# Two-layer graph attention over an adjacency matrix, with a general fallback

A Trainium2 kernel in raw Bass, and a series of changes to it. Each change is traced through the code, then its result is given.

The sync queue streams each adjacency tile as two halves through the four slots of `adj_sb`, and the Scalar engine casts each half into `sign` in two quarters while summing `true_degree`. The Vector engine takes edge lists out of the packed words with `max` and `match_replace`, and TensorE turns each list into chunks, in which the Vector engine picks the source rows. GpSimd gathers those rows from the node table, after which the Vector and Scalar engines form leaky scores and exponentials, and the weighted sums are normalised and added to the old node values. In this main part, the order between engines, and between dependent Vector instructions, rests on semaphore counts worked out in Python, from the turn, list or node index or from a running step count. A final block under `use_general` recomputes the result by a general path when a range, degree or capacity flag is set.

## The inputs

The reference program's inputs, by name, type and shape:

~~~text
x: float32 [8192, 128]
adj: int32 [8192, 8192]
L0_gnn_W: float32 [128, 128]
L0_gnn_b_W: float32 [128]
L0_gnn_a_vec: float32 [256]
L0_gnn_b_a: float32 [1]
L1_gnn_W_w: float32 [128, 128]
L1_gnn_W_b: float32 [128]
L1_gnn_a: float32 [256, 1]
~~~

## The kernel

This version passes the check below. Parts that the changes do not touch are left out, as marked.

~~~python
import concourse.bass as bass
from concourse import mybir
from contextlib import ExitStack
import math
NODES = 8192
DIM = 128
LAYERS = 2
EPS = 1e-5
TILE = 128
TILES = NODES // TILE
ONE, POS_T, NEG_S = DIM, DIM + 1, DIM + 2
EXT = DIM + 3
TABLE = DIM + 2
LEAK = 0.2
NO_EDGE = 9e15
MAX_T, MAX_S, MAX_W, MAX_B = 16.0, 32.0, 1.0, 128.0
LIMITS = [MAX_W, MAX_B, MAX_S, MAX_T]
PLANES = 8
WORDS = NODES // PLANES
BANK = 512
QUARTERS = 4
QCOLS = NODES // QUARTERS
HALVES = 2
HCOLS = NODES // HALVES
ADJ_SLOTS = 4
ROW_C, OFF_C, END_C, SEL_C = 0, 1, 2, 3
EDGES_PER_ROW = 4
MARGIN = 4.0
LIST_SLOTS = 4
WEIGHT_SLOTS = 8
EXT_SLOTS = 4
X_SLOTS = 3
X_GROUP = 4
X_GROUPS = TILES // X_GROUP
NODE_ROUNDS = 7
class EdgeList:
    def __init__(self, ident, tile, part, parts, cap, groups, chunks, base):
        self.id, self.tile, self.part, self.parts = ident, tile, part, parts
        self.cap, self.groups, self.chunks, self.base = cap, groups, chunks, base
        self.order = None
        self.first = None
# ... lines 42 to 53 left out
LISTS, CHUNKS = plan_lists()
EDGE_SLOTS = 0
for _e in LISTS:
    _e.first, EDGE_SLOTS = EDGE_SLOTS, EDGE_SLOTS + _e.cap
OF_TILE = [[e for e in LISTS if e.tile == t] for t in range(TILES)]
MAX_CHUNKS = max(e.chunks for e in LISTS)
MAX_CAP = max(e.cap for e in LISTS)
MAX_PICKS = max(e.cap * e.chunks for e in LISTS)
class Unit:
    def __init__(self, tile, lists, first, last):
        self.tile, self.lists, self.first, self.last = tile, lists, first, last
# ... lines 65 to 107 left out
ORDER, EXTRACT, UNITS, SUMS, ROUNDS = plan_rounds()
TURN_0 = ORDER.index(0)
SUM_ORDER = [[u for k in range(ROUNDS) for u in SUMS.get(k, [])], UNITS]
FIRST_UNIT = [0, len(UNITS)]
U_OF = [{id(u): n for n, u in enumerate(us)} for us in SUM_ORDER]
FINISHED = [[u.tile for u in us if u.last] for us in SUM_ORDER]
F_OF = [{t: n for n, t in enumerate(ts)} for ts in FINISHED]
G_OF = []
# ... lines 116 to 121 left out
        for _e in _u.lists:
            _done += _e.chunks
            _slots[G_OF[_l][_e.id] % LIST_SLOTS] += _e.chunks
            SUMMED[_l][_e.id] = _done
            GATHERED[_l][_e.id] = _slots[G_OF[_l][_e.id] % LIST_SLOTS]
IN_ORDER = [[e for u in us for e in u.lists] for us in SUM_ORDER]
BY_G = IN_ORDER[0] + IN_ORDER[1]
KEPT = [sum(not e.groups and e.order <= n for e in LISTS) for n in range(len(LISTS))]
PARTIAL_OF = [{id(u): sum(not (v.first and v.last) for v in SUM_ORDER[l][:n]) + l * len(OF_TILE[0])
               for n, u in enumerate(SUM_ORDER[l])} for l in range(LAYERS)]
NODES_OF_ROUND = [list(range(TILES * k // NODE_ROUNDS, TILES * (k + 1) // NODE_ROUNDS)) for k in range(NODE_ROUNDS)]
def gat_kernel(nc, x, adj, w_0, b_w_0, a_vec_0, b_a_0, w_1, b_w_1, a_1, out):
    F32, F16, BF16, I8, I32, FP8 = (mybir.dt.float32, mybir.dt.float16, mybir.dt.bfloat16, mybir.dt.int8, mybir.dt.int32,
                                     mybir.dt.float8e4)
    ALU, ACT, AX = mybir.AluOpType, mybir.ActivationFunctionType, mybir.AxisListType
    ds = bass.ds
    table = [nc.dram_tensor(f"node_table_{l}", (NODES, TABLE), F32, kind="Internal").ap() for l in range(LAYERS)]
    st_dram = [nc.dram_tensor(f"t_and_neg_s_{l}", (2, NODES), F32, kind="Internal").ap() for l in range(LAYERS)]
    x1_dram = nc.dram_tensor("x_after_layer_0", (NODES, DIM), F32, kind="Internal").ap()
    with ExitStack() as ctx:
        def sb(name, shape, dt):
            return ctx.enter_context(nc.sbuf_tensor(name, shape, dt))
        def ps(name, cols=BANK):
            return ctx.enter_context(nc.psum_tensor(name, [128, cols], F32))
        def sem(name):
            return ctx.enter_context(nc.semaphore(name))
        adj_sb = sb("adj_sb", [128, ADJ_SLOTS, HCOLS], I32)
        sign_bytes, gathered_bytes = 2 * NODES, LIST_SLOTS * MAX_CHUNKS * TABLE * 4
        work = sb("work", [128, sign_bytes + gathered_bytes], FP8)
        sign = work[:, 0:sign_bytes].rearrange("p (s c) -> p s c", s=2)
        gathered = work[:, sign_bytes:sign_bytes + gathered_bytes].bitcast(F32).rearrange("p (s c d) -> p s c d", s=LIST_SLOTS, d=TABLE)
        member = sb("member", [128, CHUNKS * TILE], FP8)
        x_in = sb("x_in", [128, X_SLOTS, X_GROUP, DIM], F32)
        words_0 = sb("words_0", [128, WORDS], F32)
        slots = sb("slots", [128, 2, 8 * 16], F32)
        slots_b = sb("slots_b", [128, 2, 8 * 16], F32)
        found = sb("found", [128, 2, MAX_CAP], F32)
        found_i = sb("found_i", [128, 2, MAX_CAP], I32)
        word_i = sb("word_i", [128, 2, MAX_CAP], I32)
        bits = sb("bits", [128, 2, MAX_CAP * PLANES], I32)
        column = sb("column", [128, 2, MAX_CAP * PLANES], F32)
        keys = sb("keys", [128, 2, MAX_CAP * PLANES], F32)
        keys_b = column
        row_list = sb("row_list", [128, 2, 2 + MAX_CAP], F32)
        is_edge = sb("is_edge", [128, EDGE_SLOTS], I8)
        list_hi = sb("list_hi", [128, 2, SEL_C + MAX_CAP], BF16)
        list_lo = sb("list_lo", [128, 2, SEL_C + MAX_CAP], BF16)
        begun = sb("begun", [128, 2, MAX_CHUNKS * TILE], FP8)
        rank = sb("rank", [128, 2, MAX_CHUNKS], F32)
        at_rank = sb("at_rank", [128, 2, MAX_PICKS], F32)
        chosen_sum = sb("chosen_sum", [128, 2, MAX_CHUNKS], F32)
        source = sb("source", [128, CHUNKS], I32)
        row_of = sb("row_of", [128, CHUNKS], F32)
        degree = sb("degree", [128, len(LISTS)], F32)
        tile_degree = sb("tile_degree", [128, 2, 1], F32)
        true_degree = sb("true_degree", [128, QUARTERS * TILES], F32)
        overfull = sb("overfull", [128, len(LISTS)], F32)
# ... lines 179 to 200 left out
        ident = sb("ident", [128, 128], F32)
        ident_h = sb("ident_h", [128, PLANES, 128], F16)
        averager = sb("averager", [128, 128], F32)
        minus_half = sb("minus_half", [128, 1], F32)
# ... lines 205 to 257 left out
        N_CONST = 25 + PLANES
        x_src = [x, x1_dram]
        x_dst = [x1_dram, out]
        units_in = [SUMS, {k: [u] for k, u in enumerate(UNITS)}]
        def tiles_of(units):
            return [u.tile for u in units if u.last]
        def lists_of(units):
            return [e for u in units for e in u.lists]
        def finish_index(l, t):
            return TILES * l + F_OF[l][t]
        def node_index(l, t):
            return t if l == 0 else TILES + F_OF[0][t]
        def x_of(m):
            return x_in[:, (m // X_GROUP) % X_SLOTS, m % X_GROUP, :] if m < TILES else x_new[:, (m - TILES) % 4, :]
        def load_x_old(eng, l, t):
            n = finish_index(l, t)
            if n >= 4:
                eng.wait_ge(x_done, n - 3)
            if l:
                m = F_OF[0][t]
                eng.wait_ge(x_stored[m % 4], 16 * (m // 4 + 1))
            eng.dma_start(x_old[:, n % 4, :], x_src[l][t * TILE:(t + 1) * TILE, :]).then_inc(x_old_loaded[n % 4], 16)
        def store_x_new(eng, l, t):
            n = finish_index(l, t)
            eng.wait_ge(x_done, n + 1)
            eng.dma_start(x_dst[l][t * TILE:(t + 1) * TILE, :], x_new[:, n % 4, :]).then_inc(x_stored[n % 4], 16)
        def store_table(eng, l, t):
            m = node_index(l, t)
            eng.wait_ge(ext_done, m + 1)
            eng.dma_start(table[l][t * TILE:(t + 1) * TILE, :], ext[:, m % EXT_SLOTS, 0:TABLE]).then_inc(table_stored[m % EXT_SLOTS], 16)
        def wait_table(eng, l):
            for p in range(EXT_SLOTS):
                eng.wait_ge(table_stored[p], 16 * TILES // EXT_SLOTS * (l + 1))
# ... lines 291 to 293 left out
        def _(sp):
            sp.dma_start(w_raw[0][:], w_0).then_inc(weights_loaded, 16)
            sp.dma_start(w_raw[1][:], w_1).then_inc(weights_loaded, 16)
            x_tiles = x.rearrange("(t m) d -> m t d", m=TILE)
            for g in range(X_SLOTS):
                sp.dma_start(x_in[:, g, :, :], x_tiles[:, X_GROUP * g:X_GROUP * (g + 1), :]).then_inc(x_loaded[g], 16)
            with nc.allow_non_contiguous_dma(reason="weight vectors onto partitions, once"):
                sp.dma_start(a_raw[0][:], a_vec_0.rearrange("(c p) -> p c", p=DIM)).then_inc(weights_loaded, 16)
                sp.dma_start(a_raw[1][:], a_1.rearrange("(c p) o -> p (c o)", p=DIM)).then_inc(weights_loaded, 16)
                sp.dma_start(b_raw[0][:], b_w_0.rearrange("(p o) -> p o", o=1)).then_inc(weights_loaded, 16)
                sp.dma_start(b_raw[1][:], b_w_1.rearrange("(p o) -> p o", o=1)).then_inc(weights_loaded, 16)
                sp.dma_start(b_a_sb[:], b_a_0.partition_broadcast(128)).then_inc(weights_loaded, 16)
            for k, t in enumerate(ORDER):
                for h in range(HALVES):
                    n = HALVES * k + h
                    if n >= ADJ_SLOTS:
                        sp.wait_ge(cast_done, QUARTERS // HALVES * (n - ADJ_SLOTS + 1))
                    sp.dma_start(adj_sb[:, n % ADJ_SLOTS, :], adj[t * TILE:(t + 1) * TILE, HCOLS * h:HCOLS * (h + 1)]) \
                      .then_inc(adj_loaded[n % ADJ_SLOTS], 16)
            for t in FINISHED[1][:3]:
                load_x_old(sp, 1, t)
            for i, t in enumerate(FINISHED[1]):
                if i + 3 < TILES:
                    load_x_old(sp, 1, FINISHED[1][i + 3])
                store_x_new(sp, 1, t)
            for p in range(4):
                sp.wait_ge(x_stored[p], 16 * TILES // 4 * 2)
        @block.gpsimd
        def _(pool):
            pool.memset(minus_half[:], -0.5).then_inc(constants, 1)
            pool.memset(averager[:], 1.0 / NODES).then_inc(constants, 1)
            pool.memset(ident[:], 0.0).then_inc(constants, 1)
# ... lines 326 to 329 left out
            pool.affine_select(out=ident[:], in_=ident[:], compare_op=ALU.not_equal, fill=1.0, base=0,
                               pattern=[[-1, 128]], channel_multiplier=1).then_inc(constants, 1)
            pool.affine_select(out=before[:, 0, :], in_=before[:, 0, :], compare_op=ALU.is_gt, fill=0.0, base=0,
                               pattern=[[1, 128]], channel_multiplier=-1).then_inc(constants, 1)
            pool.affine_select(out=before[:, 1, :], in_=before[:, 1, :], compare_op=ALU.is_ge, fill=0.0, base=0,
# ... lines 335 to 357 left out
            def power(m):
                pool.wait_ge(var_done, m + 1)
                if m >= 2:
                    pool.wait_ge(ext_done, m - 1)
                pool.tensor_tensor(rstd[:, m % 2, :], var_eps[:, m % 2, :], minus_half[:], ALU.pow).then_inc(rstd_done, 1)
            def node_sums(l, t):
# ... lines 364 to 370 left out
                else:
                    pool.wait_ge(summed_h, m)
                    pool.tensor_tensor(h_sum[:], h_sum[:], ext[:, m % EXT_SLOTS, 0:DIM], ALU.add).then_inc(summed_h, 1)
                pool.tensor_copy(nat_v[:, :, t:t + 1], ext[:, m % EXT_SLOTS, POS_T:NEG_S + 1].rearrange("p (c o) -> p c o", o=1)) \
                    .then_inc(st_kept, 1)
            def gather(l, e):
                g = G_OF[l][e.id]
                pool.wait_ge(list_ready, e.order + 1)
                if g >= LIST_SLOTS:
                    pool.wait_ge(chunk_summed, SUMMED[(g - LIST_SLOTS) // len(LISTS)][BY_G[g - LIST_SLOTS].id])
                for c in range(e.chunks):
                    pool.indirect_dma_start(out=gathered[:, g % LIST_SLOTS, c, :], out_offset=None, in_=table[l],
                                            in_offset=bass.IndirectOffsetOnAxis(ap=source[:, e.base + c:e.base + c + 1], axis=0)) \
                        .then_inc(rows_gathered[g % LIST_SLOTS], 16)
# ... lines 385 to 405 left out
        def _(pe):
# ... lines 407 to 436 left out
            def offsets(e):
                pe.wait_ge(degree_known, e.order + 1)
                if e.order:
                    pe.wait_ge(list_ready, e.order)
                pe.matmul(ps_list[:, 0:1], before[:, 0, :], degree[:, e.id:e.id + 1], start=True, stop=True)
                pe.matmul(ps_list[:, 1:2], before[:, 1, :], degree[:, e.id:e.id + 1], start=True, stop=True).then_inc(offset_ready, 1)
            def turn_list(e):
                pe.wait_ge(split_ready, e.order + 1)
                pe.wait_ge(member_ready, e.order + 1)
                width, p = SEL_C + e.cap, e.order % 2
                for c in range(e.chunks):
                    lhs = member[:, TILE * (e.base + c):TILE * (e.base + c + 1)]
                    pe.matmul(ps_list[:, width * c:width * (c + 1)], lhs, list_hi[:, p, 0:width], start=True, stop=False,
                              skip_group_check=True)
                    mm = pe.matmul(ps_list[:, width * c:width * (c + 1)], lhs, list_lo[:, p, 0:width], start=False, stop=True,
                                   skip_group_check=True)
                mm.then_inc(list_turned, 1)
            def spread_s(l, units):
                lists = lists_of(units)
# ... lines 456 to 469 left out
            def wait_bank(n):
                l = n // len(UNITS)
                u = SUM_ORDER[l][n % len(UNITS)]
                if u.first and u.last:
                    pe.wait_ge(x_done, finish_index(l, u.tile) + 1)
                else:
                    pe.wait_ge(part_done, PARTIAL_OF[l][id(u)] + 1)
# ... lines 477 to 494 left out
            def turn(m):
                pe.wait_ge(centred_done, m + 1)
                if m >= TILES:
                    pe.wait_ge(mean_kept, 1)
                if m:
                    pe.wait_ge(copied, m)
                pe.transpose(ps_t[:, 0:DIM], centred[:, m % 2, :], ident[:]).then_inc(turned, 1)
            def project(m):
                pe.wait_ge(copied, m + 1)
                if m:
                    pe.wait_ge(ext_done, m)
                pe.matmul(ps_h[:, 0:EXT], centred_t[:, m % 2, :], w_ext[m // TILES][:], start=True, stop=True).then_inc(projected, 1)
            def close_nodes(l):
                pe.wait_ge(summed_h, TILES * (l + 1))
                pe.wait_ge(copied, TILES * (l + 1))
                pe.matmul(ps_t[:, 0:DIM], averager[:], h_sum[:], start=True, stop=True).then_inc(mean_ready, 1)
# ... lines 511 to 565 left out
        def _(act):
            def cast(k, q):
                n = HALVES * k + q // 2
                act.wait_ge(adj_loaded[n % ADJ_SLOTS], 16 * (n // ADJ_SLOTS + 1))
                if k >= 2:
                    act.wait_ge(pack_done, QUARTERS * (k - 2) + q + 1)
                t, part = ORDER[k], q % 2
                nc.scalar.activation(sign[:, k % 2, QCOLS * q:QCOLS * (q + 1)], adj_sb[:, n % ADJ_SLOTS, QCOLS * part:QCOLS * (part + 1)],
                                     ACT.Relu, saturate=False, accum_out=true_degree[:, QUARTERS * t + q:QUARTERS * t + q + 1]).then_inc(cast_done, 1)
            def keep_words():
                act.wait_ge(pack_done, QUARTERS * (TURN_0 + 1))
                nc.scalar.copy(words_0[:], packed[:]).then_inc(words_kept, 1)
            def copy_turned(m):
                act.wait_ge(turned, m + 1)
                if m >= 2:
                    act.wait_ge(projected, m - 1)
                nc.scalar.copy(centred_t[:, m % 2, :], ps_t[:, 0:DIM]).then_inc(copied, 1)
            def load_x(g):
                act.wait_ge(centred_done, X_GROUP * (g - X_SLOTS + 1))
                act.dma_start(x_in[:, g % X_SLOTS, :, :], x.rearrange("(t m) d -> m t d", m=TILE)[:, X_GROUP * g:X_GROUP * (g + 1), :]) \
                   .then_inc(x_loaded[g % X_SLOTS], 16)
            def exp(l, e):
                g = G_OF[l][e.id]
                act.wait_ge(leaky_done, g + 1)
                if g >= LIST_SLOTS:
                    act.wait_ge(weighted, SUMMED[(g - LIST_SLOTS) // len(LISTS)][BY_G[g - LIST_SLOTS].id])
                nc.scalar.activation(prob[:, g % LIST_SLOTS, 0:e.chunks], leaky[:, g % LIST_SLOTS, 0:e.chunks], ACT.Exp).then_inc(prob_done, 1)
            def node_0(m):
                if m == 0:
                    copy_turned(0)
                if m + 1 < TILES:
                    copy_turned(m + 1)
                    if (m + 1) % X_GROUP == X_GROUP - 1 and (m + 1) // X_GROUP + X_SLOTS < X_GROUPS:
                        load_x((m + 1) // X_GROUP + X_SLOTS)
                if m:
                    store_table(act, 0, m - 1)
            def cast_ahead(k, q):
                if k + 1 < TILES:
                    cast(k + 1, q)
            for q in range(QUARTERS):
                cast(0, q)
            for k in range(ROUNDS + 1):
                units, fresh = SUMS.get(k, []), tiles_of(SUMS.get(k - 1, []))
                if k < NODE_ROUNDS:
                    ms = NODES_OF_ROUND[k]
                    for q in range(QUARTERS):
                        for m in ms[len(ms) * q // QUARTERS:len(ms) * (q + 1) // QUARTERS]:
                            node_0(m)
                        cast_ahead(k, q)
                    continue
                if k == NODE_ROUNDS:
                    store_table(act, 0, TILES - 1)
                if k == TURN_0 + 1:
                    keep_words()
                cast_ahead(k, 0)
                for e in lists_of(units):
                    exp(0, e)
                cast_ahead(k, 1)
                for t in fresh:
                    store_x_new(act, 0, t)
                for t in fresh:
                    copy_turned(node_index(1, t))
                cast_ahead(k, 2)
                for t in tiles_of(SUMS.get(k - 2, [])):
                    store_table(act, 1, t)
                for t in tiles_of(SUMS.get(k, [])):
                    load_x_old(act, 0, t)
                cast_ahead(k, 3)
            for t in tiles_of(SUMS.get(ROUNDS - 1, [])):
                store_table(act, 1, t)
            for e in IN_ORDER[1]:
                exp(1, e)
        @block.vector
        def _(dve):
            steps = [0]
            def step(ins):
                steps[0] += 1
                ins.then_inc(dve_steps, 1)
                return steps[0]
            def settle(n=None):
                dve.wait_ge(dve_steps, steps[0] if n is None else n)
            def node_stats(m):
                if m >= TILES:
                    dve.wait_ge(x_done, m - TILES + 1)
                else:
                    dve.wait_ge(x_loaded[(m // X_GROUP) % X_SLOTS], 16 * (m // X_GROUP // X_SLOTS + 1))
                if m >= 2:
                    dve.wait_ge(mean_done, m - 1)
                nc.vector.bn_stats(stats[:, m % 2, :], x_of(m)).then_inc(stats_done, 1)
            def node_mean(m):
                dve.wait_ge(stats_done, m + 1)
                if m >= 2:
                    dve.wait_ge(centred_done, m - 1)
                    dve.wait_ge(var_done, m - 1)
                nc.vector.bn_aggr(mean_var[:, m % 2, :], stats[:, m % 2, :]).then_inc(mean_done, 1)
            def node_centre(m):
                dve.wait_ge(mean_done, m + 1)
                if m >= 2:
                    dve.wait_ge(turned, m - 1)
                nc.vector.tensor_scalar(centred[:, m % 2, :], x_of(m), mean_var[:, m % 2, 0:1], 0.0, ALU.subtract, ALU.max) \
                    .then_inc(centred_done, 1)
                if m >= 2:
                    dve.wait_ge(rstd_done, m - 1)
                nc.vector.tensor_scalar(var_eps[:, m % 2, :], mean_var[:, m % 2, 1:2], EPS, None, ALU.add).then_inc(var_done, 1)
            def node_ext(m):
                dve.wait_ge(projected, m + 1)
                dve.wait_ge(rstd_done, m + 1)
                if m >= EXT_SLOTS:
                    dve.wait_ge(table_stored[m % EXT_SLOTS], 16 * (m // EXT_SLOTS))
                    dve.wait_ge(summed_h, m - EXT_SLOTS + 1)
                    dve.wait_ge(st_kept, m - EXT_SLOTS + 1)
                nc.vector.scalar_tensor_tensor(out=ext[:, m % EXT_SLOTS, :], in0=ps_h[:, 0:EXT], scalar=rstd[:, m % 2, 0:1],
                                               in1=bias[m // TILES][:], op0=ALU.mult, op1=ALU.add).then_inc(ext_done, 1)
            for m in range(2):
                node_stats(m)
# ... lines 681 to 686 left out
            for l in range(LAYERS):
# ... lines 688 to 690 left out
                step(nc.vector.tensor_copy(ia[:, POS_T:POS_T + 1], a_raw[l][:, 1:2]))
                step(nc.vector.tensor_scalar(ia[:, NEG_S:NEG_S + 1], a_raw[l][:, 0:1], -1.0, None, ALU.mult))
                step(nc.vector.tensor_scalar(b_wide[l][:], ident[:], 0.0, b_raw[l][:, 0:1], ALU.mult, ALU.add))
            settle()
            for l in range(LAYERS):
# ... lines 696 to 704 left out
            settle()
            for l in range(LAYERS):
                step(nc.vector.tensor_scalar(bias[l][:, ONE:ONE + 1], bias[l][:, ONE:ONE + 1], 1.0, None, ALU.add))
            nc.vector.tensor_tensor(bias[0][:, NEG_S:NEG_S + 1], bias[0][:, NEG_S:NEG_S + 1], b_a_sb[:], ALU.subtract) \
                .then_inc(setup_dve, 1)
            settle()
            dve.wait_ge(setup_dve, LAYERS + 1)
            dve.wait_ge(constants, N_CONST)
            def group_tops(e):
                if not e.groups:
                    return
                dve.wait_ge(pack_done, QUARTERS * (ORDER.index(e.tile) + 1))
                stride = e.groups * e.parts
                for i in range(e.groups):
                    first = e.parts * i + e.part
                    ins = nc.vector.max(out=slots[:, e.order % 2, 8 * i:8 * (i + 1)], in_=packed[:, first:WORDS:stride])
                    if i == e.groups - 1:
                        ins.then_inc(tops_done, 1)
                    else:
                        step(ins)
            def largest_of(out, start, other, rounds):
                at = start
                for r in range(rounds):
                    best = step(nc.vector.max(out=out[:, 8 * r:8 * (r + 1)], in_=at))
                    if r < rounds - 1:
                        dve.wait_ge(dve_steps, best)
                        to = other[r % 2]
                        step(nc.vector.match_replace(out=to, in_to_replace=out[:, 8 * r:8 * (r + 1)], in_values=at, imm_value=-1.0))
                        settle()
                        at = to
            def word_tops(e):
                p = e.order % 2
                if e.groups:
                    dve.wait_ge(tops_done, e.order + 1 - KEPT[e.order])
                    settle()
                    n = 8 * e.groups
                    largest_of(found[:, p, 0:e.cap], slots[:, p, 0:n], [slots_b[:, p, 0:n], slots[:, p, 0:n]], e.cap // 8)
                else:
                    dve.wait_ge(words_kept, 1)
                    n = WORDS // e.parts
                    largest_of(found[:, p, 0:e.cap], words_0[:, e.part:WORDS:e.parts], [slots_b[:, p, 0:n], slots[:, p, 0:n]], e.cap // 8)
            def read_words(e):
                p = e.order % 2
                settle()
                step(nc.vector.tensor_scalar(found_i[:, p, 0:e.cap], found[:, p, 0:e.cap], float(WORDS), None, ALU.mult))
            def read_word(e):
                p = e.order % 2
                settle()
                step(nc.vector.tensor_scalar(word_i[:, p, 0:e.cap], found_i[:, p, 0:e.cap], WORDS - 1, None, ALU.bitwise_and))
            def wide(tile, e):
                return tile[:, e.order % 2, 0:e.cap * PLANES].rearrange("p (s b) -> p s b", b=PLANES)
            def read_bits(e):
                p, shape = e.order % 2, [128, e.cap, PLANES]
                step(nc.vector.tensor_tensor(wide(bits, e), found_i[:, p, 0:e.cap].unsqueeze(2).to_broadcast(shape),
                                             bit_word[:].unsqueeze(1).to_broadcast(shape), ALU.bitwise_and))
            def read_columns(e):
                p, shape = e.order % 2, [128, e.cap, PLANES]
                settle(steps[0] - 1)
                step(nc.vector.tensor_tensor(wide(column, e), word_i[:, p, 0:e.cap].unsqueeze(2).to_broadcast(shape),
                                             plane_col[:].unsqueeze(1).to_broadcast(shape), ALU.add))
            def edge_keys(e):
                p, n = e.order % 2, e.cap * PLANES
                settle()
                step(nc.vector.scalar_tensor_tensor(out=keys[:, p, 0:n], in0=bits[:, p, 0:n], scalar=0.0, in1=column[:, p, 0:n],
                                                    op0=ALU.not_equal, op1=ALU.mult))
            def edge_tops(e):
                p, n = e.order % 2, e.cap * PLANES
                settle()
                largest_of(row_list[:, p, 2:2 + e.cap], keys[:, p, 0:n], [keys_b[:, p, 0:n], keys[:, p, 0:n]], e.cap // 8)
            def know_degree(e):
                if e.parts > 1:
                    return
                dve.wait_ge(cast_done, QUARTERS * (ORDER.index(e.tile) + 1))
                nc.vector.tensor_reduce(degree[:, e.id:e.id + 1], true_degree[:, QUARTERS * e.tile:QUARTERS * (e.tile + 1)], AX.X, ALU.add) \
                    .then_inc(degree_known, 1)
            def count_edges(e):
                p, found_in = e.order % 2, is_edge[:, e.first:e.first + e.cap]
                settle()
                step(nc.vector.tensor_scalar(found_in, row_list[:, p, 2:2 + e.cap], 0.0, None, ALU.is_gt))
                if e.parts > 1:
                    settle()
                    nc.vector.tensor_reduce(degree[:, e.id:e.id + 1], found_in, AX.X, ALU.add).then_inc(degree_known, 1)
            def keep_offsets(e):
                p = e.order % 2
                dve.wait_ge(offset_ready, e.order + 1)
                return step(nc.vector.tensor_copy(row_list[:, p, 0:2], ps_list[:, 0:2]))
            def spread_rows(e):
                p, n, width = e.order % 2, e.chunks * TILE, 2 + e.cap
                if e.order >= 2:
                    dve.wait_ge(list_turned, e.order - 1)
                kept = keep_offsets(e)
                dve.wait_ge(dve_steps, kept)
                high = step(nc.vector.tensor_copy(list_hi[:, p, OFF_C:OFF_C + width], row_list[:, p, 0:width]))
                begin = step(nc.vector.tensor_scalar(begun[:, p, 0:n], count_h[:, 0:n], row_list[:, p, 0:1], None, ALU.is_ge, saturate=False))
                dve.wait_ge(dve_steps, high)
                nc.vector.tensor_tensor(list_lo[:, p, OFF_C:OFF_C + width], row_list[:, p, 0:width], list_hi[:, p, OFF_C:OFF_C + width],
                                        ALU.subtract).then_inc(split_ready, 1)
                dve.wait_ge(dve_steps, begin)
                nc.vector.scalar_tensor_tensor(out=member[:, TILE * e.base:TILE * e.base + n], in0=count_h[:, 0:n],
                                               scalar=row_list[:, p, 1:2], in1=begun[:, p, 0:n], op0=ALU.is_lt, op1=ALU.mult, saturate=False) \
                    .then_inc(member_ready, 1)
                step(nc.vector.tensor_scalar(overfull[:, e.id:e.id + 1], row_list[:, p, 1:2], float(-n), None, ALU.add))
            def choose_sources(e):
                p, c, width = e.order % 2, e.chunks, SEL_C + e.cap
                lists = ps_list[:, 0:width * c].rearrange("p (c w) -> p c w", w=width)
                shape = [128, c, e.cap]
                flat = at_rank[:, p, 0:c * e.cap].rearrange("p (c s) -> p c s", s=e.cap)
                dve.wait_ge(list_turned, e.order + 1)
                step(nc.vector.tensor_tensor(rank[:, p, 0:c], place[:, 0:c], lists[:, :, OFF_C:OFF_C + 1].rearrange("p c o -> p (c o)"),
                                             ALU.subtract))
                step(nc.vector.tensor_copy(row_of[:, e.base:e.base + c], lists[:, :, ROW_C:ROW_C + 1].rearrange("p c o -> p (c o)")))
                settle(steps[0] - 1)
                step(nc.vector.tensor_tensor(flat, count_s[:, 0:e.cap].unsqueeze(1).to_broadcast(shape),
                                             rank[:, p, 0:c].unsqueeze(2).to_broadcast(shape), ALU.is_equal))
                settle()
                step(nc.vector.tensor_tensor(flat, flat, lists[:, :, SEL_C:width], ALU.mult))
                settle()
                step(nc.vector.tensor_reduce(chosen_sum[:, p, 0:c], flat, AX.X, ALU.add))
                settle()
                nc.vector.tensor_scalar(source[:, e.base:e.base + c], chosen_sum[:, p, 0:c], -1.0, 0.0, ALU.add, ALU.max) \
                    .then_inc(list_ready, 1)
            def add_s_and_t(l, e):
                g = G_OF[l][e.id]
                slot = g % LIST_SLOTS
                dve.wait_ge(rows_gathered[slot], 16 * GATHERED[l][e.id])
                if g >= LIST_SLOTS:
                    dve.wait_ge(leaky_done, g - LIST_SLOTS + 1)
                nc.vector.tensor_tensor(z[:, slot, 0:e.chunks], ps_s[:, MAX_CHUNKS * slot:MAX_CHUNKS * slot + e.chunks],
                                        gathered[:, slot, 0:e.chunks, POS_T:POS_T + 1].rearrange("p c o -> p (c o)"), ALU.add) \
                    .then_inc(z_done, 1)
            def leak(l, e):
                g = G_OF[l][e.id]
                slot = g % LIST_SLOTS
                dve.wait_ge(z_done, g + 1)
                if g >= LIST_SLOTS:
                    dve.wait_ge(prob_done, g - LIST_SLOTS + 1)
                nc.vector.scalar_tensor_tensor(out=leaky[:, slot, 0:e.chunks], in0=z[:, slot, 0:e.chunks], scalar=LEAK,
                                               in1=z[:, slot, 0:e.chunks], op0=ALU.mult, op1=ALU.max).then_inc(leaky_done, 1)
            def mark_lone(l, u):
# ... lines 844 to 853 left out
                if n >= 2:
                    dve.wait_ge(x_done, n - 1)
                nc.vector.tensor_scalar(lone[:, n % 2, :], ident[:], of_tile, None, ALU.is_gt).then_inc(lone_done, 1)
            def weigh(l, e):
                g = G_OF[l][e.id]
                slot = g % LIST_SLOTS
                dve.wait_ge(prob_done, g + 1)
                dve.wait_ge(list_ready, e.order + 1)
                for c in range(e.chunks):
                    w = SUMMED[l][e.id] - e.chunks + c
# ... lines 864 to 867 left out
            def add_part(l, u):
# ... lines 869 to 876 left out
                else:
                    dve.wait_ge(part_done, PARTIAL_OF[l][id(u)])
                    i = OF_TILE[0].index(of)
                    nc.vector.tensor_tensor(part_sum[:, i % 2, :], part_sum[:, 1 - i % 2, :], here, ALU.add).then_inc(part_done, 1)
            def whole(l, u):
                if u.first:
                    n = FIRST_UNIT[l] + U_OF[l][id(u)]
                    return acc[n % 2]
                return part_sum[:, (len(OF_TILE[u.tile]) - 1) % 2, :]
            def invert(l, u):
                add_part(l, u)
                if not u.last:
                    return
                n = finish_index(l, u.tile)
                if not u.first:
                    dve.wait_ge(part_done, PARTIAL_OF[l][id(u)] + 1)
                nc.vector.reciprocal(rden[:, n % 2, :], whole(l, u)[:, DIM:DIM + 1]).then_inc(rden_done, 1)
            def finish(l, u):
# ... lines 895 to 902 left out
                ins = nc.vector.scalar_tensor_tensor(out=x_new[:, n % 4, :], in0=whole(l, u)[:, 0:DIM], scalar=rden[:, n % 2, :],
                                                     in1=x_old[:, n % 4, :], op0=ALU.mult, op1=ALU.add)
                ins.then_inc(x_done, 1)
            def keep_largest(l, k, values):
                step(nc.vector.tensor_reduce(largest[:, n_limits * l + k:n_limits * l + k + 1], values, AX.X, ALU.max,
                                             apply_absolute_value=True))
            def open_layer(l):
                dve.wait_ge(st_kept, TILES * (l + 1))
                t_all, neg_s = nat[:, 0:TILES], nat[:, TILES:2 * TILES]
                if l:
                    dve.wait_ge(s_spread, len(LISTS))
                high = step(nc.vector.tensor_scalar(s_parts[:, :, 0], neg_s, -1.0, None, ALU.mult))
                keep_largest(l, 0, w_ext[l][:, 0:DIM])
                dve.wait_ge(dve_steps, high)
# ... lines 917 to 921 left out
                keep_largest(l, 2, neg_s)
                dve.wait_ge(dve_steps, middle)
                left = step(nc.vector.tensor_tensor(s_left[:, 1, :], s_left[:, 0, :], s_parts[:, :, 1], ALU.subtract))
                keep_largest(l, 3, t_all)
                settle()
                nc.vector.tensor_copy(s_parts[:, :, 2], s_left[:, 1, :]).then_inc(s_ready, 1)
                dve.wait_ge(mean_ready, l + 1)
                nc.vector.tensor_copy(mean_row[:, 0:DIM], ps_t[:, 0:DIM]).then_inc(mean_kept, 1)
            def mark_broken():
                for l in range(LAYERS):
                    for k in range(n_limits):
                        step(nc.vector.memset(limit_row[:, n_limits * l + k:n_limits * l + k + 1], LIMITS[k]))
                step(nc.vector.tensor_reduce(degrees[:, 0:1], is_edge[:], AX.X, ALU.add))
                dve.wait_ge(cast_done, QUARTERS * TILES)
                step(nc.vector.tensor_reduce(degrees[:, 1:2], true_degree[:], AX.X, ALU.add))
                step(nc.vector.tensor_reduce(fullest[:], overfull[:], AX.X, ALU.max))
                settle()
                step(nc.vector.tensor_tensor(broken[:, 0:LAYERS * n_limits], largest[:], limit_row[:], ALU.is_gt))
                step(nc.vector.tensor_tensor(broken[:, n_flags - 2:n_flags - 1], degrees[:, 0:1], degrees[:, 1:2], ALU.not_equal))
                step(nc.vector.tensor_scalar(broken[:, n_flags - 1:n_flags], fullest[:], 0.0, None, ALU.is_gt))
                settle()
                dve.engine_nop().then_inc(broken_known, 1)
            def choose_path():
                dve.wait_ge(broken_counted, 1)
                step(nc.vector.tensor_reduce(verdict[:], ps_t[:, 0:n_flags], AX.X, ALU.max))
                settle()
                nc.vector.tensor_scalar(use_general[:], verdict[:], 0.0, None, ALU.is_gt).then_inc(path_known, 1)
            def find_edges(e):
                word_tops(e)
                read_words(e)
                read_word(e)
                read_bits(e)
                read_columns(e)
                edge_keys(e)
                edge_tops(e)
                count_edges(e)
            pending = []
            def choose_pending():
                while pending:
                    choose_sources(pending.pop())
            def rest_of(e):
                know_degree(e)
                choose_pending()
                find_edges(e)
                spread_rows(e)
                pending.append(e)
            for k in range(ROUNDS + 1):
                units, done = SUMS.get(k, []), SUMS.get(k - 1, [])
                lists, fresh = EXTRACT.get(k, []), [node_index(1, t) for t in tiles_of(done)]
                if k < NODE_ROUNDS:
# ... lines 972 to 1032 left out
            def scores(u):
                dve.wait_ge(s_spread, G_OF[1][u.lists[-1].id] + 1)
                for e in u.lists:
                    add_s_and_t(1, e)
                for e in u.lists:
                    leak(1, e)
# ... lines 1039 to 1069 left out
        G = [GeneralSems(l) for l in range(LAYERS)]
        general_block = ctx.enter_context(nc.Block())
        def in_order(eng, counter, base, steps):
            done = [0]
            def step(ins):
                done[0] += 1
                assert done[0] <= steps
                ins.then_inc(counter, 1)
                eng.wait_ge(counter, base + done[0])
                eng.nop(nofuse=True)
            return step
# ... lines 1081 to 1102 left out
        def _(pool):
            with pool.If(pool.value_load(use_general[0:1, 0:1]) > 0):
                for l in range(LAYERS):
                    with pool.Fori(0, TILES) as t:
                        pool.wait_ge(G[l].x_normal, t + 1)
                        pool.nop(nofuse=True)
                        pool.tensor_tensor(rstd[:, 0, :], var_eps[:, 0, :], minus_half[:], ALU.pow).then_inc(G[l].scaled, 1)
# ... lines 1110 to 1161 left out
        def _(dve):
            node_steps, row_steps = 5, 7
            with dve.If(dve.value_load(use_general[0:1, 0:1]) > 0):
                for l in range(LAYERS):
                    g = G[l]
                    with dve.Fori(0, TILES) as t:
# ... lines 1168 to 1172 left out
                        step(nc.vector.tensor_scalar(centred[:, 0, :], x_old[:, 0, :], mean_var[:, 0, 0:1], 0.0,
                                                     ALU.subtract, ALU.max))
                        nc.vector.tensor_scalar(var_eps[:, 0, :], mean_var[:, 0, 1:2], EPS, None, ALU.add).then_inc(g.x_normal, 1)
                        dve.wait_ge(g.scaled, t + 1)
                        dve.wait_ge(g.projected, t + 1)
# ... lines 1178 to 1189 left out
                    with dve.Fori(0, TILES) as t:
# ... lines 1191 to 1199 left out
                        step(nc.vector.tensor_reduce(row_max, score, AX.X, ALU.max))
                        nc.vector.tensor_scalar(score, score, row_max, None, ALU.subtract).then_inc(g.shifted, 1)
                        dve.wait_ge(g.exp_done, t + 1)
                        dve.nop(nofuse=True)
# ... lines 1204 to 1207 left out
                        nc.vector.scalar_tensor_tensor(out=x_new[:, 0, :], in0=acc[0][:, 0:DIM], scalar=row_scale,
                                                       in1=x_old[:, 0, :], op0=ALU.mult, op1=ALU.add).then_inc(g.x_done, 1)
                        dve.wait_ge(g.x_done, t + 1)
                        dve.nop(nofuse=True)
_INS = ['x', 'adj', 'L0_gnn_W', 'L0_gnn_b_W', 'L0_gnn_a_vec', 'L0_gnn_b_a', 'L1_gnn_W_w', 'L1_gnn_W_b', 'L1_gnn_a']
def kernel(**inputs):
# ... lines 1214 to 1219 left out
    for name in _INS:
        a = _np.ascontiguousarray(inputs[name])
        arrays[f"in_{name}_dram"] = a
        args.append(nc.dram_tensor(f"in_{name}_dram", a.shape, _mybir.dt.from_np(a.dtype), kind="ExternalInput").ap())
    args.append(nc.dram_tensor("out_0_dram", (NODES, DIM), _mybir.dt.float32, kind="ExternalOutput").ap())
# ... lines 1225 to 1228 left out
~~~

## The check

Each version is built for the chip and then run in the instruction-level simulator with its race detector on. The run must end, and the outputs must be finite and agree with the reference within bounds. A version can fail by a data race (a PSUM bank conflict among them), a semaphore race, a deadlock, NaN or inf, wrong values, a read of memory that it has not written, or a refusal by the build. The simulator fills memory that was never written with NaN and refuses most reads of bytes that still belong to an earlier tile.

## Change 1, to the kernel above

~~~diff
--- before.py
+++ after.py
@@ -741,6 +741,8 @@
                     largest_of(found[:, p, 0:e.cap], slots[:, p, 0:n], [slots_b[:, p, 0:n], slots[:, p, 0:n]], e.cap // 8)
                 else:
                     dve.wait_ge(words_kept, 1)
+                    if e.order >= 2:
+                        dve.wait_ge(list_ready, e.order - 1)
                     n = WORDS // e.parts
                     largest_of(found[:, p, 0:e.cap], words_0[:, e.part:WORDS:e.parts], [slots_b[:, p, 0:n], slots[:, p, 0:n]], e.cap // 8)
             def read_words(e):
@@ -790,8 +792,6 @@
                 return step(nc.vector.tensor_copy(row_list[:, p, 0:2], ps_list[:, 0:2]))
             def spread_rows(e):
                 p, n, width = e.order % 2, e.chunks * TILE, 2 + e.cap
-                if e.order >= 2:
-                    dve.wait_ge(list_turned, e.order - 1)
                 kept = keep_offsets(e)
                 dve.wait_ge(dve_steps, kept)
                 high = step(nc.vector.tensor_copy(list_hi[:, p, OFF_C:OFF_C + width], row_list[:, p, 0:width]))
~~~

The change drops the `list_turned` wait from `spread_rows` and adds a `list_ready` wait to the branch of `word_tops` for lists without groups. Two things are to be checked: whether `turn_list` has finished reading a half of `list_hi` and `list_lo` before `spread_rows` rewrites it for any list, and whether `choose_sources` for the list two earlier is issued before the new wait.

`turn_list` reads half `e.order % 2` of `list_hi` and `list_lo`, and its last matmul raises `list_turned`. The Trainium skill's TensorE page says matmuls complete in program order, so that count covers every read. Take order 5: its half was last used by order 3, and the dropped wait asked for `list_turned` of 4. `spread_rows` still calls `keep_offsets` before it writes `high`, and that waits for `offset_ready` of 6. `offsets` for order 5 first waits for `list_ready` of 5, which the last instruction of `choose_sources` for order 4 raises after waiting for `list_turned` of 5. That exceeds 4, so the half is free. Orders 0 and 1 have no earlier reader.

The new wait, in the branch for lists without groups, is `list_ready` of `e.order - 1`, raised by the list two earlier. `rest_of` appends its list at its end, and the next `rest_of` drains `pending` at its start. `rest_of` for a list without groups also runs `choose_pending` before `find_edges`, which calls `word_tops`. The increment of the list two earlier therefore comes from an instruction earlier in the Vector stream, so the wait needs nothing issued after it.

Verdict: it passes the check.

Result: the version passed the check.

## Change 2, to the kernel above

~~~diff
--- before.py
+++ after.py
@@ -303,6 +303,13 @@
                 sp.dma_start(b_raw[0][:], b_w_0.rearrange("(p o) -> p o", o=1)).then_inc(weights_loaded, 16)
                 sp.dma_start(b_raw[1][:], b_w_1.rearrange("(p o) -> p o", o=1)).then_inc(weights_loaded, 16)
                 sp.dma_start(b_a_sb[:], b_a_0.partition_broadcast(128)).then_inc(weights_loaded, 16)
+            def serve_round(r):
+                for t in tiles_of(SUMS.get(r - 2, [])):
+                    store_x_new(sp, 0, t)
+                for t in tiles_of(SUMS.get(r - 3, [])):
+                    store_table(sp, 1, t)
+                for t in tiles_of(SUMS.get(r + 1, [])):
+                    load_x_old(sp, 0, t)
             for k, t in enumerate(ORDER):
                 for h in range(HALVES):
                     n = HALVES * k + h
@@ -310,6 +317,9 @@
                         sp.wait_ge(cast_done, QUARTERS // HALVES * (n - ADJ_SLOTS + 1))
                     sp.dma_start(adj_sb[:, n % ADJ_SLOTS, :], adj[t * TILE:(t + 1) * TILE, HCOLS * h:HCOLS * (h + 1)]) \
                       .then_inc(adj_loaded[n % ADJ_SLOTS], 16)
+                serve_round(k - 3)
+            for k in range(TILES - 3, ROUNDS + 4):
+                serve_round(k)
             for t in FINISHED[1][:3]:
                 load_x_old(sp, 1, t)
             for i, t in enumerate(FINISHED[1]):
@@ -617,20 +627,24 @@
                     store_table(act, 0, TILES - 1)
                 if k == TURN_0 + 1:
                     keep_words()
-                cast_ahead(k, 0)
+                if k < TILES:
+                    cast(k, 0)
+                for t in tiles_of(SUMS.get(k - 2, [])):
+                    store_table(act, 1, t)
+                if k < TILES:
+                    cast(k, 1)
                 for e in lists_of(units):
                     exp(0, e)
-                cast_ahead(k, 1)
                 for t in fresh:
                     store_x_new(act, 0, t)
+                if k < TILES:
+                    cast(k, 2)
                 for t in fresh:
                     copy_turned(node_index(1, t))
-                cast_ahead(k, 2)
-                for t in tiles_of(SUMS.get(k - 2, [])):
-                    store_table(act, 1, t)
                 for t in tiles_of(SUMS.get(k, [])):
                     load_x_old(act, 0, t)
-                cast_ahead(k, 3)
+                if k < TILES:
+                    cast(k, 3)
             for t in tiles_of(SUMS.get(ROUNDS - 1, [])):
                 store_table(act, 1, t)
             for e in IN_ORDER[1]:
@@ -714,6 +728,8 @@
                 if not e.groups:
                     return
                 dve.wait_ge(pack_done, QUARTERS * (ORDER.index(e.tile) + 1))
+                if e.order >= 2:
+                    dve.wait_ge(list_ready, e.order - 1)
                 stride = e.groups * e.parts
                 for i in range(e.groups):
                     first = e.parts * i + e.part
@@ -741,6 +757,8 @@
                     largest_of(found[:, p, 0:e.cap], slots[:, p, 0:n], [slots_b[:, p, 0:n], slots[:, p, 0:n]], e.cap // 8)
                 else:
                     dve.wait_ge(words_kept, 1)
+                    if e.order >= 2:
+                        dve.wait_ge(list_ready, e.order - 1)
                     n = WORDS // e.parts
                     largest_of(found[:, p, 0:e.cap], words_0[:, e.part:WORDS:e.parts], [slots_b[:, p, 0:n], slots[:, p, 0:n]], e.cap // 8)
             def read_words(e):
~~~

The change adds `serve_round` transfers on `sp`, replaces `cast_ahead` with `cast` in the later rounds, and adds `list_ready` waits to `group_tops` and `word_tops`. Two things are to be checked: whether each turn is cast into `sign` once, so that `cast_done` matches its readers' counts, and whether each transfer that `serve_round` issues raises `x_old_loaded`, `x_stored` or `table_stored` once per tile.

Four `cast(0, q)` calls precede the rounds. Rounds 0 to 6 still use `cast_ahead(k, q)`, which casts turn `k + 1`, so turns 0 to 7 are cast and `cast_done` stands at 32. Round 7 then calls `cast(7, q)`, so turn 7 is cast twice.

The first half of turn 7 is load n = 14, in slot 2 of `adj_sb`, and its cast waits for `adj_loaded[2]` of 64. Load n = 18 uses the same slot and waits only for `cast_done` of 2 × (18 - 4 + 1) = 30. The first two quarters of turn 7 already bring 28 + 2 = 30. `sp` may thus overwrite slot 2, raising the semaphore towards 80, while the second `cast(7, 0)` reads it behind a wait for 64. No line orders the two.

ACT also keeps `store_x_new`, `store_table` and `load_x_old`, while `serve_round` issues the same transfers for the tiles in `SUMS` on `sp`, so their semaphores rise by 32 per tile. That second fault comes later: rounds 0 to 6 end in `continue`, and round 7 starts `cast(7, 0)` before any of the doubled calls on ACT. The unordered read of `adj_sb` is a data race.

Verdict: it fails with a data race.

Result: the version failed with a data race.

~~~text
RaceCondition: Single-core race (core 0)
READ(adj_sb) without proper synchronization with prior op WRITE(adj_sb) that updates adj_loaded_2 to 80, but this READ only waited on adj_loaded_2 >= 64. The prior op is SDMA packets on HWDGE queue of SP (qSPDynamicHW) engines 0,1,2,3,4,5,6,7,8,9,10,11,12,13,14,15 (#28 on engine 0).
Prior Instruction I-95 :  SP DMACopy wait:S[cast_done]>=30 out=[dt.int32@adj_sb_set+8192:[[16384, 128], [1, 4096]]] in=[dt.int32@in_adj_dram_set+66060288:[[8192, 128], [1, 4096]]] queue=qSPDynamicHW mode=Copy oob_is_err=True cce_op=AluOpType.bypass single_packet=False ant_dge_precooked=True  update:S[adj_loaded_2]+=16
[cut]
~~~

## Change 3, on top of change 1

~~~diff
--- before.py
+++ after.py
@@ -303,6 +303,13 @@
                 sp.dma_start(b_raw[0][:], b_w_0.rearrange("(p o) -> p o", o=1)).then_inc(weights_loaded, 16)
                 sp.dma_start(b_raw[1][:], b_w_1.rearrange("(p o) -> p o", o=1)).then_inc(weights_loaded, 16)
                 sp.dma_start(b_a_sb[:], b_a_0.partition_broadcast(128)).then_inc(weights_loaded, 16)
+            def serve_round(r):
+                for t in tiles_of(SUMS.get(r - 2, [])):
+                    store_x_new(sp, 0, t)
+                for t in tiles_of(SUMS.get(r - 3, [])):
+                    store_table(sp, 1, t)
+                for t in tiles_of(SUMS.get(r + 1, [])):
+                    load_x_old(sp, 0, t)
             for k, t in enumerate(ORDER):
                 for h in range(HALVES):
                     n = HALVES * k + h
@@ -310,6 +317,9 @@
                         sp.wait_ge(cast_done, QUARTERS // HALVES * (n - ADJ_SLOTS + 1))
                     sp.dma_start(adj_sb[:, n % ADJ_SLOTS, :], adj[t * TILE:(t + 1) * TILE, HCOLS * h:HCOLS * (h + 1)]) \
                       .then_inc(adj_loaded[n % ADJ_SLOTS], 16)
+                serve_round(k - 3)
+            for k in range(TILES - 3, ROUNDS + 4):
+                serve_round(k)
             for t in FINISHED[1][:3]:
                 load_x_old(sp, 1, t)
             for i, t in enumerate(FINISHED[1]):
@@ -611,26 +621,30 @@
                     for q in range(QUARTERS):
                         for m in ms[len(ms) * q // QUARTERS:len(ms) * (q + 1) // QUARTERS]:
                             node_0(m)
-                        cast_ahead(k, q)
+                        cast(k, q)
                     continue
                 if k == NODE_ROUNDS:
                     store_table(act, 0, TILES - 1)
                 if k == TURN_0 + 1:
                     keep_words()
-                cast_ahead(k, 0)
+                if k < TILES:
+                    cast(k, 0)
+                for t in tiles_of(SUMS.get(k - 2, [])):
+                    store_table(act, 1, t)
+                if k < TILES:
+                    cast(k, 1)
                 for e in lists_of(units):
                     exp(0, e)
-                cast_ahead(k, 1)
                 for t in fresh:
                     store_x_new(act, 0, t)
+                if k < TILES:
+                    cast(k, 2)
                 for t in fresh:
                     copy_turned(node_index(1, t))
-                cast_ahead(k, 2)
-                for t in tiles_of(SUMS.get(k - 2, [])):
-                    store_table(act, 1, t)
                 for t in tiles_of(SUMS.get(k, [])):
                     load_x_old(act, 0, t)
-                cast_ahead(k, 3)
+                if k < TILES:
+                    cast(k, 3)
             for t in tiles_of(SUMS.get(ROUNDS - 1, [])):
                 store_table(act, 1, t)
             for e in IN_ORDER[1]:
@@ -714,6 +728,8 @@
                 if not e.groups:
                     return
                 dve.wait_ge(pack_done, QUARTERS * (ORDER.index(e.tile) + 1))
+                if e.order >= 2:
+                    dve.wait_ge(list_ready, e.order - 1)
                 stride = e.groups * e.parts
                 for i in range(e.groups):
                     first = e.parts * i + e.part
@@ -792,6 +808,8 @@
                 return step(nc.vector.tensor_copy(row_list[:, p, 0:2], ps_list[:, 0:2]))
             def spread_rows(e):
                 p, n, width = e.order % 2, e.chunks * TILE, 2 + e.cap
+                if e.order >= 2:
+                    dve.wait_ge(list_turned, e.order - 1)
                 kept = keep_offsets(e)
                 dve.wait_ge(dve_steps, kept)
                 high = step(nc.vector.tensor_copy(list_hi[:, p, OFF_C:OFF_C + width], row_list[:, p, 0:width]))
~~~

The change adds `serve_round` transfers on `sp`, uses `cast` for `cast_ahead` in all rounds, adds a `list_ready` wait to `group_tops` and restores the `list_turned` wait. Two things are to be checked: whether `x_stored`, `table_stored` and `x_old_loaded` rise once for each tile's transfer, and whether every turn, the first included, adds exactly `QUARTERS` to `cast_done`.

`sp` calls `serve_round` for every r from -3 to `ROUNDS + 3`, so each finished tile of layer 0 gets one `store_x_new`, one `store_table` and one `load_x_old` there. ACT keeps its own three calls for the same tiles, so `x_stored`, `table_stored` and `x_old_loaded` rise by 32 per tile. ACT reaches its copies no earlier than round 7, since the node rounds end in `continue`.

The loop `for q in range(QUARTERS): cast(0, q)` still stands before the rounds, and round 0 now calls `cast(k, q)` with k = 0. Turn 0 adds 8 to `cast_done`, not 4. Its first half is n = 0, slot 0 of `adj_sb`, read behind `adj_loaded[0]` of 16. Load n = 4 reuses slot 0 and waits for `cast_done` of 2, which the first two casts give. `serve_round(-3)` and `serve_round(-2)` ask `SUMS` only for negative rounds and issue nothing before it.

ACT runs two `node_0` calls before its second `cast(0, 0)`. That read waits for 16 while load n = 4 raises the semaphore to 32, so nothing orders the overwrite against it: a data race in round 0, ahead of the doubled transfers.

Verdict: it fails with a data race.

Result: the version failed with a data race.

~~~text
RaceCondition: Single-core race (core 0)
READ(adj_sb) without proper synchronization with prior op WRITE(adj_sb) that updates adj_loaded_0 to 32, but this READ only waited on adj_loaded_0 >= 16. The prior op is SDMA packets on HWDGE queue of SP (qSPDynamicHW) engines 0,1,2,3,4,5,6,7,8,9,10,11,12,13,14,15 (#14 on engine 0).
Prior Instruction I-67 :  SP DMACopy wait:S[cast_done]>=2 out=[dt.int32@adj_sb_set:[[16384, 128], [1, 4096]]] in=[dt.int32@in_adj_dram_set+58720256:[[8192, 128], [1, 4096]]] queue=qSPDynamicHW mode=Copy oob_is_err=True cce_op=AluOpType.bypass single_packet=False ant_dge_precooked=True  update:S[adj_loaded_0]+=16
[cut]
~~~

## Change 4, on top of change 1

~~~diff
--- before.py
+++ after.py
@@ -131,8 +131,7 @@
                for n, u in enumerate(SUM_ORDER[l])} for l in range(LAYERS)]
 NODES_OF_ROUND = [list(range(TILES * k // NODE_ROUNDS, TILES * (k + 1) // NODE_ROUNDS)) for k in range(NODE_ROUNDS)]
 def gat_kernel(nc, x, adj, w_0, b_w_0, a_vec_0, b_a_0, w_1, b_w_1, a_1, out):
-    F32, F16, BF16, I8, I32, FP8 = (mybir.dt.float32, mybir.dt.float16, mybir.dt.bfloat16, mybir.dt.int8, mybir.dt.int32,
-                                     mybir.dt.float8e4)
+    F32, F16, BF16, I32, FP8 = mybir.dt.float32, mybir.dt.float16, mybir.dt.bfloat16, mybir.dt.int32, mybir.dt.float8e4
     ALU, ACT, AX = mybir.AluOpType, mybir.ActivationFunctionType, mybir.AxisListType
     ds = bass.ds
     table = [nc.dram_tensor(f"node_table_{l}", (NODES, TABLE), F32, kind="Internal").ap() for l in range(LAYERS)]
@@ -163,7 +162,7 @@
         keys = sb("keys", [128, 2, MAX_CAP * PLANES], F32)
         keys_b = column
         row_list = sb("row_list", [128, 2, 2 + MAX_CAP], F32)
-        is_edge = sb("is_edge", [128, EDGE_SLOTS], I8)
+        is_edge = sb("is_edge", [128, EDGE_SLOTS], FP8)
         list_hi = sb("list_hi", [128, 2, SEL_C + MAX_CAP], BF16)
         list_lo = sb("list_lo", [128, 2, SEL_C + MAX_CAP], BF16)
         begun = sb("begun", [128, 2, MAX_CHUNKS * TILE], FP8)
@@ -782,7 +781,7 @@
             def count_edges(e):
                 p, found_in = e.order % 2, is_edge[:, e.first:e.first + e.cap]
                 settle()
-                step(nc.vector.tensor_scalar(found_in, row_list[:, p, 2:2 + e.cap], 0.0, None, ALU.is_gt))
+                step(nc.vector.tensor_scalar(found_in, row_list[:, p, 2:2 + e.cap], 0.0, None, ALU.is_gt, saturate=False))
                 if e.parts > 1:
                     settle()
                     nc.vector.tensor_reduce(degree[:, e.id:e.id + 1], found_in, AX.X, ALU.add).then_inc(degree_known, 1)
~~~

The change stores `is_edge` as `FP8` instead of `I8`, removes the name `I8`, and passes `saturate=False` to the comparison in `count_edges`. Two things are to be checked: whether the sums over `is_edge` into `degree` and `degrees` remain exact edge counts with the new element type, and whether no other line of `gat_kernel` needs `I8`.

`count_edges` writes the result of `ALU.is_gt` into `is_edge`, so every element is 0 or 1, and float8e4 holds both exactly. `saturate=False` changes neither value, since both are in range; `spread_rows` already writes its `is_ge` result into the FP8 tile `begun` in the same way. Both element types take one byte, so the tile keeps its size and the slice `e.first:e.first + e.cap` its bytes.

The printed readers are the `tensor_reduce` into `degree` and the one into `degrees`, both with `ALU.add`. The Trainium skill's VectorE page gives fp32 compute, exact for integers below 2^24. A row has at most `EDGE_SLOTS` ones at one byte each, and a partition's 224 KiB keeps that far below 2^24. Both sums stay exact counts, and the `settle()` calls around the write are unchanged.

`I8` stands in two printed lines: the unpacking at the top of `gat_kernel` and the declaration of `is_edge`. The diff rewrites both, and the new unpacking pairs five names with five types. No other printed line reads `I8`, and `FP8` is bound before `is_edge` is declared.

Verdict: it passes the check.

Result: the version passed the check.
